# A change to a kernel

A Trainium2 kernel in raw Bass. Each change is traced through the code before it is run; then its result is given, and at the end why.

## The inputs

The reference program's inputs, by name, type and shape:

~~~text
x: float32 [8, 256, 128]
ctx_1024: float32 [8, 256, 128]
mask_BxS_ik0: int32 [8, 256]
mask_Bx1x1xS2_ff0: float32 [8, 1, 1, 256]
L0_ffn_W1: float32 [512, 128]
L0_ffn_b1: float32 [512]
L0_ffn_W2: float32 [128, 512]
L0_ffn_b2: float32 [128]
L1_xattn_Wq: float32 [128, 1024]
L1_xattn_Wkv: float32 [128, 2048]
L1_xattn_Wout: float32 [1024, 128]
L1_xattn_bout: float32 [128]
L1_ffn_bn_gamma: float32 [128]
L1_ffn_bn_beta: float32 [128]
L1_ffn_w_q: float32 [2048, 128]
L1_ffn_keys_p: float32 [8, 32, 2, 128]
L1_ffn_down: float32 [8192, 128]
L1_ffn_up: float32 [8192, 128]
L2_xattn_Wq: float32 [128, 128]
L2_xattn_bq: float32 [128]
L2_xattn_Wk: float32 [128, 128]
L2_xattn_bk: float32 [128]
L2_xattn_Wv: float32 [128, 128]
L2_xattn_bv: float32 [128]
L2_xattn_Wo: float32 [128, 128]
L2_xattn_bo: float32 [128]
L2_ffn_w_red: float32 [128, 16]
L2_ffn_wg: float32 [8, 16]
L2_ffn_W1: float32 [8, 128, 256]
L2_ffn_b1: float32 [8, 256]
L2_ffn_W2: float32 [8, 256, 128]
L2_ffn_b2: float32 [8, 128]
L3_xattn_Wq: float32 [128, 1024]
L3_xattn_Wk: float32 [128, 1024]
L3_xattn_Wv: float32 [128, 1024]
L3_xattn_Wo: float32 [1024, 128]
L3_ffn_gate_w: float32 [8, 128]
L3_ffn_we_gate: float32 [8, 128, 128]
L3_ffn_we_up: float32 [8, 128, 128]
L3_ffn_we_down: float32 [8, 128, 128]
L3_ffn_ws_gate: float32 [256, 128]
L3_ffn_ws_up: float32 [256, 128]
L3_ffn_ws_down: float32 [128, 256]
~~~

## The kernel

This version passes the check below. Parts that the changes do not touch are left out, as marked.

~~~python
from contextlib import ExitStack
import concourse.bass as bass
from concourse import mybir
from concourse.alu_op_type import AluOpType as ALU
ACT = mybir.ActivationFunctionType
AX = mybir.AxisListType.X
F32 = mybir.dt.float32
BF16 = mybir.dt.bfloat16
I32 = mybir.dt.int32
U32 = mybir.dt.uint32
P = 128
D = 128
BATCH, SEQ = 8, 256
TOKENS = BATCH * SEQ
TILES = TOKENS // P
TPB = SEQ // P
HEADS = 16
PAIRS = HEADS // 2
GROUP = 512
GROUPS = TOKENS // GROUP
TPG = GROUP // P
EPS = 1e-5
PENALTY = 1.0e6
RSQRT_SEED = float(0x5F3759DF)
NEWTON = 3
LN_CHAIN = 4 * NEWTON
# ... lines 27 to 30 left out
    layer.ot, layer.km, layer.qt, layer.vc, layer.ctx = c["ot"], c["km"], c["qt"], c["vc"], c["ctx"]
    layer.xn, layer.ln, layer.stat, layer.nat = c["xn"], c["ln"], c["stat"], c["nat"]
    layer.stages = c["stages"]
class Attention:
    def __init__(self, kind, base):
        self.kind = kind
# ... lines 37 to 41 left out
        self.uses = {part: [u for t in range(PAIRS) for slot in "ABC" for u in self.bank_uses(part, t, slot)]
                     for part in ("first", "loop", "last")}
# ... lines 44 to 50 left out
        for part, times in (("pre", 1), ("first", 1), ("loop", BATCH - 2), ("last", 1), ("epi", 1)):
# ... lines 52 to 55 left out
        self.after = {k: base[k] + v * BATCH * PAIRS for k, v in per.items()}
        self.after.update(
# ... lines 58 to 61 left out
            ctx=base["ctx"] + BATCH, xn=base["xn"] + TPB * BATCH, ln=base["ln"] + BATCH,
            stat=base["stat"] + 7 * BATCH, nat=base["nat"] + (BATCH if kind == "raw" else 0),
            stages=base["stages"] + 1, fill=fills, drain=drains)
    def bank_uses(self, part, t, slot):
        before, after = part != "first", part != "last"
# ... lines 67 to 99 left out
    def drained(self, part, b, use, whole=True):
        names = self.uses[part]
        n = self.drain0[part] + sum(self.drains_of(u) for u in names[:names.index(use) + whole])
        return n + (b - 1) * sum(self.drains_of(u) for u in names_loop(self)) if part == "loop" else n
# ... lines 104 to 107 left out
def build(nc, w, out, layers):
    with ExitStack() as ctx:
        def sb(name, shape, dt=F32):
            return ctx.enter_context(nc.sbuf_tensor("sb_" + name, shape, dt))
        def sem(name):
            return ctx.enter_context(nc.semaphore(name))
        x = sb("x", [P, TILES, D])
        xn_all = sb("xn_all", [P, TILES, D])
# ... lines 116 to 122 left out
        mv = sb("mv", [P, TILES, 2])
        veps = sb("veps", [P, TILES])
        vhalf = sb("vhalf", [P, TILES])
        vbits = sb("vbits", [P, TILES], U32)
        c15 = sb("c15", [P, TILES])
        scratch = sb("scratch", [P, 2])
        rstd = sb("rstd", [P, TILES])
        ntmp = sb("ntmp", [P, TILES])
        ctxT_in = sb("ctxT_in", [P, SEQ])
        ctxT = sb("ctxT", [P, SEQ])
        xn = sb("xn", [P, TPB, D])
        xnT = sb("xnT", [P, SEQ])
        QT = sb("QT", [P, PAIRS, SEQ])
        KM = sb("KM", [P, PAIRS, 2, SEQ])
        VP = sb("VP", [P, TPB, HEADS, P])
        both = sb("both", [P, 4096])
# ... lines 139 to 144 left out
        OT = sb("OT", [P, PAIRS, SEQ])
# ... lines 146 to 151 left out
        keymask = xn_all[:].rearrange("p a b -> p (a b)")
# ... lines 153 to 155 left out
        WO3 = sb("WO3", [P, PAIRS, D])
        WQ2, WK2, WV2, WO2 = (sb(n, [P, D]) for n in ("WQ2", "WK2", "WV2", "WO2"))
# ... lines 158 to 164 stand in the diff
        rowpen_ready = sem("rowpen_ready")
        masked = sem("masked")
        w_in = [sem(f"w_in{i}") for i in range(8)]
        ctx_in, nat_in = sem("ctx_in"), sem("nat_in")
# ... lines 169 to 171 left out
        stage_done = sem("stage_done")
        stat_step = sem("stat_step")
        seed_ready = sem("seed_ready")
        newton_step = sem("newton_step")
        xn_ready = sem("xn_ready")
        ctx_ready = sem("ctx_ready")
        fill_done, drain_done = sem("fill_done"), sem("drain_done")
# ... lines 179 to 187 left out
        km_ready = sem("km_ready")
        qt_ready = sem("qt_ready")
# ... lines 190 to 203 stand in the diff
            both=both, KM=KM, VP=VP, stats=stats, mv=mv, veps=veps, vbits=vbits, rstd=rstd,
            onesB=onesB, w_in=w_in, const_in=const_in, stat_step=stat_step,
            seed_ready=seed_ready, newton_step=newton_step, xn_ready=xn_ready, stage_done=stage_done,
            setup_done=setup_done, seed=seed, own_wait=own_wait)
        zero = {k: 0 for k in ("scores", "exp", "rawmax", "negmax", "rinv", "norm", "tp", "pt", "av", "ot",
                               "km", "qt", "vc", "ctx", "xn", "ln", "stat", "nat", "stages", "fill", "drain")}
        kinds = LAYERS
        plan, now = [], zero
        for kind in kinds[:layers]:
# ... lines 213 to 215 left out
        for A in plan:
# ... lines 217 to 223 left out
        ffn = feed_forward(nc, ctx, sb, sem, S, w)
# ... lines 225 to 228 left out
        def _(sp):
# ... lines 230 to 245 left out
            for A in layers_attn:
# ... lines 247 to 250 left out
                with sp.Fori(0, BATCH - 1) as b:
                    sp.wait_ge(ctx_ready, A.ctx + b + 1)
                    sp.dma_start(ctxT_in[:], ctxT_v[:, bass.ts(b + 1, SEQ)]).then_inc(ctx_in, 16)
# ... lines 254 to 256 left out
                if more:
                    sp.wait_ge(ctx_ready, A.ctx + BATCH)
                    sp.dma_start(ctxT_in[:], ctxT_v[:, 0:SEQ]).then_inc(ctx_in, 16)
# ... lines 260 to 265 left out
            for kind, pairs in layer_weights:
                sp.wait_ge(w_in[layer_of[kind]], 16 * (len(pairs) or ffn.n_loads(kind)))
            sp.wait_ge(w_in[1], 16 * ffn.n_loads("ffn0"))
            sp.wait_ge(rowmask_in, 16)
            if len(plan) > layer_of["keys"]:
                sp.wait_ge(keymask_in, 16)
# ... lines 272 to 284 stand in the diff
                    for i in range(TPB):
                        last = pe.transpose(shared[:, i * P:(i + 1) * P], xn[:, i, :], ident[:])
                elif use.startswith("qk"):
                    j = int(use[2:])
                    if j == 0:
                        pe.wait_ge(ctx_ready, A.ctx + (1 if part == "pre" else b + 2))
# ... lines 291 to 295 left out
                elif use == "k":
                    pe.wait_ge(ctx_ready, A.ctx + (1 if part == "pre" else b + 2))
# ... lines 298 to 350 left out
            def weighted(part, b, t):
# ... lines 352 to 363 left out
                for h in range(2):
                    for kt in range(TPB):
                        lo = P if A.causal and kt == 1 else 0
# ... lines 367 to 371 left out
            def step(part, b, t):
                g = PAIRS * b + t
                scores(b, t)
                for use in A.bank_uses(part, t, "A"):
                    put(part, b, use)
                if not known_below(g, 2):
                    weighted(part, b if t >= 2 else b - 1, (t - 2) % PAIRS)
                for use in A.bank_uses(part, t, "B"):
                    put(part, b, use)
                if not known_below(g, 1):
                    transposes(b if t >= 1 else b - 1, (t - 1) % PAIRS)
                for use in A.bank_uses(part, t, "C"):
                    put(part, b, use)
            if A.stages:
                pe.wait_ge(stage_done, A.stages)
# ... lines 387 to 390 left out
                pe.wait_ge(w_in[layer_of[A.kind]], 16 * n)
# ... lines 392 to 397 stand in the diff
                for t in range(PAIRS):
                    step("loop", b, t)
            for t in range(PAIRS):
                step("last", BATCH - 1, t)
            weighted("last", BATCH - 1, PAIRS - 2)
            transposes(BATCH - 1, PAIRS - 1)
# ... lines 404 to 407 left out
        def _(pe):
            for A in plan:
                if isinstance(A, Attention):
                    attention_tensor(pe, A)
                else:
                    ffn.tensor(pe, A)
        def attention_scalar(act, A):
            def take(part, b, use):
# ... lines 416 to 421 stand in the diff
                        act.wait_ge(qt_ready, A.qt + b + 1)
                    act.activation(dst, shared[:, 0:SEQ], ACT.Copy).then_inc(drain_done, 1)
                elif use == "q":
                    if part != "pre":
                        act.wait_ge(qt_ready, A.qt + b + 1)
                    act.activation(qT_next, shared[:, 0:SEQ], ACT.Identity, bias=bq2[:]).then_inc(drain_done, 1)
                elif use == "k":
                    if part != "pre":
                        act.wait_ge(km_ready, A.km + PAIRS * b + PAIRS)
                    act.activation(kT_all, shared[:, 0:SEQ], ACT.Identity, bias=bk2[:]).then_inc(drain_done, 1)
                elif use.startswith("qk"):
                    act.activation(QT[:, int(use[2:]), :], shared[:, 0:SEQ], ACT.Copy,
                                   scale=64 ** -0.5).then_inc(drain_done, 1)
                    for h in range(2):
                        act.activation(KM[64 * h:64 * h + 64, int(use[2:]), h, :],
                                       shared[64 * h:64 * h + 64, SEQ:2 * SEQ], ACT.Copy).then_inc(drain_done, 1)
                elif use == "out":
                    bias = {"rows": bo1, "bias": bo2}.get(A.kind)
                    if bias is None:
                        act.activation(outT[:, 0:SEQ], shared[:, 0:SEQ], ACT.Copy).then_inc(drain_done, 1)
# ... lines 442 to 480 left out
            def step(part, b, t):
                g = PAIRS * b + t
                for use in A.bank_uses(part, t, "A"):
                    take(part, b, use)
                exps(b, t)
                if not known_below(g, 2):
                    heads_out(part, b if t >= 2 else b - 1, (t - 2) % PAIRS)
                for use in A.bank_uses(part, t, "B"):
                    take(part, b, use)
                if not A.wide and (t < 3 or part != "last"):
                    spread_keys(part, b if t < 3 else b + 1, (t + 5) % PAIRS)
                for use in A.bank_uses(part, t, "C"):
                    take(part, b, use)
# ... lines 494 to 515 left out
            for use in A.uses["epi"]:
                take("epi", BATCH, use)
        @block.scalar
        def _(act):
            for A in plan:
                if isinstance(A, Attention):
# ... lines 522 to 528 stand in the diff
                    dve.bn_stats(stats[:, i, :], x[:, TPB * b + i, :]).then_inc(stat_step, 1)
                dve.wait_ge(stat_step, base + 2)
                own_wait(dve)
# ... lines 532 to 538 stand in the diff
                    dve.tensor_scalar(xn[:, i, :], x[:, TPB * b + i, :], mv[:, i, 0:1], rstd[:, i:i + 1],
                                      ALU.subtract, ALU.mult).then_inc(xn_ready, 1)
            def take_context(b):
                dve.wait_ge(ctx_in, 16 * (A.ctx + b + 1))
                dve.tensor_copy(ctxT[:], ctxT_in[:]).then_inc(ctx_ready, 1)
            def take(part, b, use):
# ... lines 545 to 550 stand in the diff
                            "p (h c) -> p h c", h=HEADS), bv2[:].rearrange("p (h c) -> p h c", h=HEADS),
                            ALU.add).then_inc(drain_done, 1)
                elif use.startswith("v"):
                    m = int(use[1:])
                    src = shared[:].rearrange("p (kt pp h c) -> p kt pp h c", kt=TPB, pp=2, h=2)
                    for h in range(2):
                        dst = VP[:, :, 4 * m + h:4 * m + 4:2, 64 * h:64 * h + 64]
                        dve.tensor_copy(dst, src[:, :, :, h, :]).then_inc(drain_done, 1)
                elif use == "back":
                    xb = x[:, bass.ds(TPB * (b - 1), TPB), :]
                    last = dve.tensor_tensor(xb, shared[:, 0:SEQ].rearrange("p (i d) -> p i d", i=TPB), xb, ALU.add)
                    last.then_inc(drain_done, 1)
# ... lines 563 to 604 left out
            def step(part, b, t):
# ... lines 606 to 622 left out
                if t == PAIRS - 1 and more and not A.wide:
                    dve.wait_ge(drain_done, A.drained(part, b, "ln" if A.kind == "raw" else "q"))
# ... lines 625 to 627 left out
                if t == 3 and more and A.wide:
                    dve.wait_ge(fill_done, A.fills(part, b, "qk7"))
                    take_context(b + 1)
                if t == 1 and A.kind == "raw":
                    values_raw(b)
                for use in A.bank_uses(part, t, "B"):
# ... lines 634 to 641 stand in the diff
            dve.wait_ge(zeros_done, A.zeros)
            if A.kind == "rows":
                dve.wait_ge(rowmask_in, 16)
                dve.tensor_scalar(rowpen[:], rowmask[:], -1.0, PENALTY, ALU.add, ALU.mult).then_inc(rowpen_ready, 1)
# ... lines 646 to 654 stand in the diff
                dve.wait_ge(drain_done, A.drained("pre", 0, "ln" if A.kind == "raw" else "q"))
                dve.tensor_copy(QT[:, 0, :], qT_next).then_inc(qt_ready, 1)
            for t in range(PAIRS):
                step("first", 0, t)
            with dve.Fori(1, BATCH - 1) as b:
                for t in range(PAIRS):
                    step("loop", b, t)
            for t in range(PAIRS):
                step("last", BATCH - 1, t)
# ... lines 664 to 669 stand in the diff
            dve.nop().then_inc(stage_done, 1)
# ... lines 671 to 694 stand in the diff
            def step(part, b, t):
                g = PAIRS * b + t
                for qt in range(TPB):
                    keys = P if A.causal and qt == 0 else SEQ
                    pool.wait_ge(rinv_ready, A.rinv + 2 * g + qt + 1)
                    p = PR[:, t % 2, qt, :, 0:keys]
# ... lines 701 to 714 stand in the diff
                for t in range(PAIRS):
                    step("loop", b, t)
            for t in range(PAIRS):
                step("last", BATCH - 1, t)
        def clear(pool, A):
            pool.memset(VP[:], 0.0).then_inc(zeros_done, 1)
            if A.wide:
                pool.memset(KM[:], 0.0).then_inc(zeros_done, 1)
        @block.gpsimd
        def _(pool):
            for A, following in zip(plan, plan[1:] + [None]):
# ... lines 726 to 743 stand in the diff
EXPERTS = 8
CAPACITY = 640
def feed_forward(nc, ctx, sb, sem, S, w):
    x, xn_all, xnT_all, ident, identB = (S[n] for n in ("x", "xn_all", "xnT_all", "ident", "identB"))
    bank, outT, QT, OT, both, KM, VP = (S[n] for n in ("bank", "outT", "QT", "OT", "both", "KM", "VP"))
    stats, mv, veps, vbits, rstd = (S[n] for n in ("stats", "mv", "veps", "vbits", "rstd"))
    onesB, w_in, const_in = S["onesB"], S["w_in"], S["const_in"]
    stat_step, seed_ready, newton_step, xn_ready = (S[n] for n in ("stat_step", "seed_ready", "newton_step", "xn_ready"))
    stage_done, setup_done = S["stage_done"], S["setup_done"]
# ... lines 753 to 764 left out
    bnstats, bnmv = sb("bnstats", [P, GROUPS, 6]), sb("bnmv", [P, 2])
    bn_a, bn_c = sb("bn_a", [P, 1]), sb("bn_c", [P, 1])
    xbT = QT[:, 2, :].rearrange("p (a b) -> p a b", a=2)
    sims = OT[:].rearrange("p a b -> p (a b)").rearrange("p (g n) -> p g n", g=4)
    top = sb("top", [P, 2, 16, TOPK])
# ... lines 770 to 777 stand in the diff
    b2parts = sb("b2parts", [P, 3, D], BF16)
    wredT, wg = sb("wredT", [16, P]), sb("wg", [8, 16])
# ... lines 780 to 786 left out
    before = sb("before", [P, P], BF16)
    lgT = OT[0:8].rearrange("p a b -> p (a b)")
    gt = {n: sb("g_" + n, [P, TILES, EXPERTS]) for n in ("lg", "m8", "e8", "idxf", "oh1", "oh2", "comb", "t1", "pre", "r")}
    idx8 = sb("idx8", [P, TILES, EXPERTS], U32)
    gs = {n: sb("gs_" + n, [P, TILES]) for n in ("z", "zi", "p1", "p2", "den", "di", "w1", "w2")}
# ... lines 792 to 800 stand in the diff
    lnT_done, xnT_ready = sem("lnT_done"), sem("xnT_ready")
    up_done = [sem(f"up_done{i}") for i in range(4)]
# ... lines 803 to 827 left out
    F = Layers()
    F.lnT_done = lnT_done
    lists = {
# ... lines 831 to 834 left out
        "ffn3": ((gateW[:, 1, :], "gateW3"), (WG, "WG"), (WU, "WU"), (WD, "WD"), (SG, "SG"), (SU, "SU"), (SD, "SD"),
                 (before, "before")),
    }
    layer_no = {"ffn0": 1, "ffn1": 3, "ffn2": 5, "ffn3": 7}
    def loads(sp, kind):
        for dst, name in lists[kind]:
# ... lines 841 to 860 stand in the diff
            for i in range(TPG):
                last = pe.transpose(bank[g][:, i * P:(i + 1) * P], xn_all[:, TPG * g + i, :], ident[:])
            last.then_inc(lnT_done, 1)
    def norm_scalar(act, A):
        for g in range(GROUPS):
            act.wait_ge(lnT_done, GROUPS * A.index + g + 1)
            act.activation(xnT_all[:, g * GROUP:(g + 1) * GROUP], bank[g][:], ACT.Copy).then_inc(xnT_ready, 1)
    def back_tensor(pe, A, g, home):
        pe.wait_ge(outT_ready[A.index], g + 1)
        if not known_zero(g):
            pe.wait_ge(added[A.index], g)
        for i in range(TPG):
            last = pe.transpose(home[:, i * P:(i + 1) * P], outT[:, i * P:(i + 1) * P], ident[:])
        last.then_inc(back_done[A.index], 1)
    def out_scalar(act, A, g, home, bias=None):
        act.wait_ge(out_ready[A.index], g + 1)
        if bias is None:
            act.activation(outT[:], home[:], ACT.Copy).then_inc(outT_ready[A.index], 1)
        else:
            act.activation(outT[:], home[:], ACT.Identity, bias=bias).then_inc(outT_ready[A.index], 1)
    def add_vector(dve, A, g, home):
        dve.wait_ge(back_done[A.index], g + 1)
        xg = x[:, bass.ds(TPG * g, TPG), :]
        dve.tensor_tensor(xg, home[:].rearrange("p (i d) -> p i d", i=TPG), xg, ALU.add).then_inc(added[A.index], 1)
    def known_zero(g):
        return isinstance(g, int) and g == 0
    def groups(eng, body):
# ... lines 888 to 893 stand in the diff
        pe.matmul(bank[6][:, 0:2], onesF[:], abssum[:], start=True, stop=True).then_inc(abs_sum, 1)
        norm_tensor(pe, A)
        pe.wait_ge(tern_step, 10)
        def body(g):
            if known_zero(g):
                pe.wait_ge(xnT_ready, GROUPS * A.index + GROUPS)
            for s in range(4):
                if not known_zero(g):
                    pe.wait_ge(act_ready[0], 4 * g - 4 + s + 1)
                pe.matmul(bank[s][:], W1T[:, s * P:(s + 1) * P], xnT_all[:, bass.ts(g, GROUP)],
                          start=True, stop=True).then_inc(up_done[0], 1)
            if not known_zero(g):
                pe.wait_ge(outT_ready[0], g)
            for s in range(4):
                pe.wait_ge(act_ready[0], 4 * g + s + 1)
                last = pe.matmul(bank[4][:], W2T[:, s * P:(s + 1) * P], hidden[:, s, :], start=(s == 0), stop=(s == 3))
            last.then_inc(out_ready[0], 1)
            back_tensor(pe, A, g, bank[5])
        groups(pe, body)
    def scalar0(act, A):
# ... lines 914 to 918 left out
        def body(g):
            for s in range(4):
                act.wait_ge(up_done[0], 4 * g + s + 1)
                if not known_zero(g):
                    act.wait_ge(out_ready[0], g)
                act.activation(hidden[:, s, :], bank[s][:], ACT.Gelu, bias=b1c[:, s:s + 1]).then_inc(act_ready[0], 1)
            if not known_zero(g):
# ... lines 926 to 932 stand in the diff
               .then_inc(scale_ready, 1)
            dve.wait_ge(scale_ready, 1)
            dve.tensor_scalar(neghalf[:], half[:], -0.5, None, ALU.mult).then_inc(scale_ready, 1)
            dve.wait_ge(scale_ready, 2)
            dve.tensor_scalar(half[:], half[:], 0.5, None, ALU.mult).then_inc(scale_ready, 1)
            dve.wait_ge(scale_ready, 3)
            for n, wt in enumerate((W1T, W2T)):
                dve.tensor_scalar(above, wt[:], half[:, n:n + 1], None, ALU.is_gt).then_inc(tern_step, 1)
                dve.tensor_scalar(below, wt[:], neghalf[:, n:n + 1], None, ALU.is_lt).then_inc(tern_step, 1)
                dve.wait_ge(tern_step, 5 * n + 2)
                dve.tensor_tensor(above, above, below, ALU.subtract).then_inc(tern_step, 1)
                dve.wait_ge(tern_step, 5 * n + 3)
                dve.tensor_tensor(below, above, wt[:], ALU.subtract).then_inc(tern_step, 1)
# ... lines 946 to 953 stand in the diff
            step(t, far, t, t)
        with eng.Fori(1, GROUPS - 1) as g:
            for t in range(TPG):
                step(far, far, TPG * g + t, t)
        for t in range(TPG):
            step(far, TPG - 1 - t, TILES - TPG + t, t)
    def weight_bank(t, c):
        return bank[(2, 6)[t % 2] + c // 4][:, (c % 4) * P:(c % 4 + 1) * P]
    def tensor1(pe, A):
# ... lines 963 to 993 left out
        def step(first, last_, i, t):
            if first > 0:
                upper(first - 1, i - 1, t - 1)
            for h in range(PK_HEADS):
                pe.wait_ge(gated_ready, PK_HEADS * i + h + 1)
                if h == 0 and first > 1:
                    pe.wait_ge(mixed, 2 * i - 2)
                for c in range(CHUNKS):
                    last = pe.matmul(weight_bank(t, c), gated[:, h % 4, c * P:(c + 1) * P], ident[:],
                                     is_transpose=True, start=(h == 0 and c % 4 == 0),
                                     stop=(h == PK_HEADS - 1 and c % 4 == 3), skip_group_check=True)
                last.then_inc(wT_done, 1)
                if h == 1 and last_ > 1:
                    similar(first + 2, i + 2, t)
                if h == 3 and last_ > 0:
                    lower(first + 1, i + 1)
# ... lines 1010 to 1014 left out
    def scalar1(act, A):
# ... lines 1016 to 1031 left out
        def step(first, last_, i, t):
            if last_ > 1:
                inputs(first + 2, i + 2, t)
            if last_ > 0:
                copy_sims(first + 1, i + 1, t + 1)
            for half_ in range(2):
                act.wait_ge(up_done[1], 2 * i + half_ + 1)
                if half_ == 0 and first > 1:
                    act.wait_ge(back_done[1], i - 1)
                act.activation(HG[:, t % 2, 4 * half_:4 * half_ + 4, :],
                               bank[4 + half_][:].rearrange("p (c n) -> p c n", c=4), ACT.Gelu).then_inc(act_ready[1], 1)
            for h in range(PK_HEADS):
                n = PK_HEADS * i + h
                act.wait_ge(sum_ready, n + 1)
                if first > 0 or h >= 4:
                    act.wait_ge(wT_done, n - 3)
                act.activation(gated[:, h % 4, :], pairsum[:, h % 4, :], ACT.Sigmoid).then_inc(sig_ready, 1)
# ... lines 1049 to 1052 left out
    def pool1(pool, A):
        def step(first, last_, i, t):
            pool.wait_ge(sims_ready, i + 1)
            s = sims[:, t % 4, :].rearrange("p (h q k) -> p h q k", h=PK_HEADS, q=2)
            for h in range(PK_HEADS):
                if first > 0 or h >= 4:
                    pool.wait_ge(gated_ready, PK_HEADS * i + h - 3)
                dst = pairsum[:, h % 4, :].rearrange("p (i j) -> p i j", i=NK)
                pool.tensor_tensor(dst, s[:, h, 0, :].unsqueeze(2).broadcast_to([P, NK, NK]),
# ... lines 1062 to 1078 stand in the diff
        dve.tensor_tensor(bn_c[:], bnmv[:, 0:1], bn_a[:], ALU.mult).then_inc(bn_step, 1)
        dve.wait_ge(bn_step, 2)
        dve.tensor_tensor(bn_c[:], beta[:], bn_c[:], ALU.subtract).then_inc(bn_ready, 1)
        def choose(i, t):
            dve.wait_ge(sims_ready, i + 1)
            S["own_wait"](dve)
# ... lines 1085 to 1094 left out
            S["own_wait"](dve, 1)
            for h in range(PK_HEADS):
                dve.max(best[:, t % 2, h, :], combos[:, h * 64:(h + 1) * 64]).then_inc(best_done, 1)
        def mix(i, t):
            dve.wait_ge(wT_done, PK_HEADS * i + PK_HEADS)
            dve.wait_ge(act_ready[1], 2 * i + 2)
            for half_ in range(2):
                hg = HG[:, t % 2, 4 * half_:4 * half_ + 4, :]
                wt = bank[(2, 6)[t % 2] + half_][:].rearrange("p (c n) -> p c n", c=4)
                dve.tensor_tensor(hg, wt, hg, ALU.mult).then_inc(mixed, 1)
        def add_tile(i):
            dve.wait_ge(back_done[1], i + 1)
            xi = x[:, bass.ds(i, 1), :].rearrange("p a d -> p (a d)")
            dve.tensor_tensor(xi, bank[1][:, 0:D], xi, ALU.add).then_inc(added[1], 1)
        def step(first, last_, i, t):
            if last_ > 0:
                choose(i + 1, t + 1)
            if first > 0:
                mix(i - 1, t - 1)
            dve.wait_ge(best_done, PK_HEADS * i + PK_HEADS)
            for h in range(PK_HEADS):
                dve.wait_ge(sig_ready, PK_HEADS * i + h + 1)
                dve.scalar_tensor_tensor(out=gated[:, h % 4, :], in0=pairsum[:, h % 4, :],
                                         scalar=best[:, t % 2, h, TOPK - 1:TOPK], in1=gated[:, h % 4, :],
                                         op0=ALU.is_ge, op1=ALU.mult).then_inc(gated_ready, 1)
                if h == 3 and first > 0:
                    add_tile(i - 1)
# ... lines 1122 to 1127 stand in the diff
        for g in range(GROUPS):
            if g == 0:
                pe.wait_ge(xnT_ready, GROUPS * A.index + GROUPS)
# ... lines 1131 to 1134 left out
        pe.wait_ge(lg_ready[k], GROUPS)
# ... lines 1136 to 1144 left out
        for i in range(TILES):
            home = bank[4 + i // 8][:].bitcast(BF16)
# ... lines 1147 to 1161 left out
    def gate_vector(dve, A):
# ... lines 1163 to 1196 left out
        else:
# ... lines 1198 to 1208 left out
            pre = gt["pre"]
# ... lines 1210 to 1224 left out
    def tensor2(pe, A):
# ... lines 1226 to 1238 left out
        def body(g):
# ... lines 1240 to 1259 left out
    def scalar2(act, A):
# ... lines 1261 to 1265 left out
        def body(g):
            for n in range(16):
                act.wait_ge(up_done[2], 16 * g + n + 1)
                if not (known_zero(g) and n < 4):
                    act.wait_ge(gated_done[0], 16 * g + n - 3)
                act.activation(act_ring[:, n % 4, :], bank[n % 4][:], ACT.Gelu, bias=f1b[:, n:n + 1])\
                   .then_inc(act_ready[2], 1)
            act.wait_ge(down_done[0], 16 * g + 16)
            if not known_zero(g):
# ... lines 1275 to 1281 stand in the diff
        dve.tensor_reduce(wnorm[:, 0:1], wsq[:], AX, ALU.add).then_inc(gate_w_step, 1)
        dve.wait_ge(gate_w_step, 3)
# ... lines 1284 to 1287 left out
        dve.tensor_scalar(wgn[:], wg[:], wnorm[:, 3:4], None, ALU.mult).then_inc(gate_w_step, 2)
# ... lines 1289 to 1292 left out
        dve.tensor_tensor(b2pad[:], b2pad[:], b2parts[:, 0, :], ALU.subtract).then_inc(b2_step, 1)
# ... lines 1294 to 1296 left out
        dve.tensor_tensor(b2pad[:], b2pad[:], b2parts[:, 1, :], ALU.subtract).then_inc(b2_step, 1)
# ... lines 1298 to 1303 left out
        def body(g):
            for n in range(16):
                dve.wait_ge(act_ready[2], 16 * g + n + 1)
                if n % 2 == 0:
                    dve.wait_ge(bc_done[0], 8 * g + n // 2 + 1)
                if not (known_zero(g) and n < 4):
# ... lines 1310 to 1317 stand in the diff
            return WG[:, n, :], WU[:, n, :], WD[:, n, :]
        return SG[:, n - EXPERTS, :], SU[:, n - EXPERTS, :], SD[:, n - EXPERTS, :]
    def tensor3(pe, A):
# ... lines 1321 to 1327 left out
        def body(g):
# ... lines 1329 to 1347 left out
    def scalar3(act, A):
# ... lines 1349 to 1351 left out
        def body(g):
            for n in range(UNITS):
                act.wait_ge(up_done[3], UNITS * g + n + 1)
                if not (known_zero(g) and n < 4):
                    act.wait_ge(prod_step, UNITS * g + n - 3)
                act.activation(act_ring[:, n % 4, :], bank[2 * (n % 2)][:], ACT.Silu).then_inc(act_ready[3], 1)
            act.wait_ge(down_done[1], UNITS * g + UNITS)
            if not known_zero(g):
# ... lines 1360 to 1366 stand in the diff
        def body(g):
            for n in range(UNITS):
                dve.wait_ge(act_ready[3], UNITS * g + n + 1)
                if not (known_zero(g) and n < 4):
                    dve.wait_ge(down_done[1], UNITS * g + n - 3)
                up_bank = bank[2 * (n % 2) + 1]
                if n < EXPERTS:
# ... lines 1374 to 1377 left out
                    dve.tensor_tensor(gated_ring[:, n % 4, :], bank[4 + n % 2][:], shared_u[:, n % 4, :],
                                      ALU.mult).then_inc(gated_done[1], 1)
                else:
                    dve.tensor_tensor(gated_ring[:, n % 4, :], up_bank[:], act_ring[:, n % 4, :], ALU.mult)\
# ... lines 1382 to 1389 stand in the diff
    def tensor(pe, A):
        pe.wait_ge(stage_done, A.stages)
        {"ffn0": tensor0, "ffn1": tensor1, "ffn2": tensor2, "ffn3": tensor3}[A.kind](pe, A)
# ... lines 1393 to 1409 stand in the diff
def kernel(**inputs):
# ... lines 1411 to 1423 left out
def lay_out(np, ml_dtypes, **i):
# ... lines 1425 to 1435 left out
    ctx = i["ctx_1024"]
    wkv = i["L1_xattn_Wkv"]
    a = dict(
        x=c(i["x"].reshape(TILES, P, D).transpose(1, 0, 2)),
        ctxT=c(ctx.reshape(TOKENS, D).T),
        ctx=c(ctx.reshape(BATCH, TPB, P, D).transpose(0, 2, 1, 3)),
# ... lines 1442 to 1461 left out
        before=(np.arange(P)[:, None] < np.arange(P)[None, :]).astype(bf),
# ... lines 1463 to 1470 left out
~~~

## The check

Each version is built for the chip and then run in the instruction-level simulator with its race detector on. The run must end, and the outputs must be finite and agree with the reference within bounds. A version can fail by a data race, a semaphore race, a deadlock, NaN or inf, wrong values, a read of memory that it has not written, or a refusal by the build. The simulator fills memory that was never written with NaN and refuses most reads of bytes that still belong to an earlier tile. The race detector takes semaphore waits and drains, with what follows from them, as order. Queue order serves between TensorE's matmuls and transposes, except in the row-tile case below; on another engine it does not order a compute instruction's write after an earlier compute instruction's read, whatever the distance. It also counts as data races, when nothing orders them, two engines on one PSUM bank and 32-partition quadrant, reads included; two matmuls from different row tiles of one tiling mode into one bank and quadrant; and two Pool instructions in which different Q7 cores both read or both write the same 16 partitions, the cores being counted from each operand's start partition. A wait on an engine's compute instruction covers its earlier compute instructions. Most reads of SBUF or PSUM bytes last written under another tensor's name are refused, padding included.

## Change 1, to the kernel above

~~~diff
--- before.py
+++ after.py
@@ -158,7 +158,6 @@
         bq2, bk2, bo2, bo1 = (sb(n, [P, 1]) for n in ("bq2", "bk2", "bo2", "bo1"))
         bv2 = sb("bv2", [P, D])
         bank = [ctx.enter_context(nc.psum_tensor(f"bank{i}", [P, GROUP], F32)) for i in range(8)]
-        shared = bank[7]
         x_in = sem("x_in")
         const_in = sem("const_in")
         rowmask_in, keymask_in = sem("rowmask_in"), sem("keymask_in")
@@ -190,14 +189,14 @@
         vc_ready = sem("vc_ready")
         def own_wait(dve, cell=0):
             dve.memset(scratch[:, cell:cell + 1], 0.0)
-        def seed(dve, variance, n, at):
-            dve.tensor_scalar(veps[:, 0:n], variance, EPS, None, ALU.add).then_inc(stat_step, 1)
-            dve.tensor_scalar(vhalf[:, 0:n], variance, EPS, -0.5, ALU.add, ALU.mult).then_inc(stat_step, 1)
+        def seed(dve, variance, lo, hi, at):
+            dve.tensor_scalar(veps[:, lo:hi], variance, EPS, None, ALU.add).then_inc(stat_step, 1)
+            dve.tensor_scalar(vhalf[:, lo:hi], variance, EPS, -0.5, ALU.add, ALU.mult).then_inc(stat_step, 1)
             dve.wait_ge(stat_step, at + 2)
-            dve.tensor_scalar(vbits[:, 0:n], veps[:, 0:n].bitcast(U32), 1, None,
+            dve.tensor_scalar(vbits[:, lo:hi], veps[:, lo:hi].bitcast(U32), 1, None,
                               ALU.logical_shift_right).then_inc(stat_step, 1)
             dve.wait_ge(stat_step, at + 3)
-            dve.tensor_scalar(rstd[:, 0:n].bitcast(I32), vbits[:, 0:n], -1.0, RSQRT_SEED,
+            dve.tensor_scalar(rstd[:, lo:hi].bitcast(I32), vbits[:, lo:hi], -1.0, RSQRT_SEED,
                               ALU.mult, ALU.add).then_inc(seed_ready, 1)
         S = dict(
             x=x, xn_all=xn_all, xnT_all=xnT_all, ident=ident, identB=identB, bank=bank, outT=outT, QT=QT, OT=OT,
@@ -272,13 +271,22 @@
             sp.wait_ge(stage_done, len(plan))
             sp.dma_start(out, x[:]).then_inc(out_done, 16)
             sp.wait_ge(out_done, 16)
+        def home(A, part, use):
+            return bank[6] if part == "pre" and A.uses["pre"].index(use) % 2 else bank[7]
         def attention_tensor(pe, A):
             WQ, WK, WV, WO = weights.get(A.kind, (None,) * 4)
             def wait_bank(part, b, use):
-                if not (part == "pre" and A.drained(part, b, use, False) == 0):
+                if part == "pre":
+                    k = A.uses["pre"].index(use)
+                    if k >= 2:
+                        pe.wait_ge(drain_done, A.drained("pre", 0, A.uses["pre"][k - 2]))
+                    if use in ("qk0", "q"):
+                        pe.wait_ge(drain_done, A.drained("pre", 0, "ln"))
+                else:
                     pe.wait_ge(drain_done, A.drained(part, b, use, False))
             def put(part, b, use):
                 wait_bank(part, b, use)
+                shared = home(A, part, use)
                 if use == "ln":
                     nxt = 0 if part == "pre" else b + 1
                     pe.wait_ge(xn_ready, A.xn + TPB * nxt + TPB)
@@ -392,6 +400,7 @@
             pe.wait_ge(zeros_done, A.zeros)
             for use in A.uses["pre"]:
                 put("pre", 0, use)
+            pe.wait_ge(drain_done, A.drained("pre", 0, A.uses["pre"][-1]))
             for t in range(PAIRS):
                 step("first", 0, t)
             with pe.Fori(1, BATCH - 1) as b:
@@ -416,6 +425,7 @@
                 if use not in ("ln", "q", "k", "out") and not use.startswith("qk"):
                     return
                 act.wait_ge(fill_done, A.fills(part, b, use))
+                shared = home(A, part, use)
                 if use == "ln":
                     dst = qT_next if A.kind == "raw" else xnT[:]
                     if A.kind == "raw" and part != "pre":
@@ -522,7 +532,11 @@
                     attention_scalar(act, A)
                 else:
                     ffn.scalar(act, A)
-        def attention_vector(dve, A):
+        def start_vector(dve, A):
+            dve.wait_ge(ctx_in, 16 * (A.ctx + 1))
+            dve.tensor_copy(ctxT[:], ctxT_in[:]).then_inc(ctx_ready, 1)
+            attention_vector(dve, A, None, only_stats=True)
+        def attention_vector(dve, A, following, only_stats=False):
             def norm_stats(b):
                 base = A.stat + 7 * b
                 for i in range(TPB):
@@ -532,7 +546,7 @@
                 for i in range(TPB):
                     dve.bn_aggr(mv[:, i, :], stats[:, i, :]).then_inc(stat_step, 1)
                 dve.wait_ge(stat_step, base + 4)
-                seed(dve, mv[:, 0:TPB, 1], TPB, base + 4)
+                seed(dve, mv[:, 0:TPB, 1], 0, TPB, base + 4)
             def normalise(b):
                 dve.wait_ge(newton_step, LN_CHAIN * (A.ln + b + 1))
                 for i in range(TPB):
@@ -545,6 +559,7 @@
                 if not (use == "back" or use in ("v", "v0", "v1", "v2", "v3")):
                     return
                 dve.wait_ge(fill_done, A.fills(part, b, use))
+                shared = home(A, part, use)
                 if use == "v":
                     for kt in range(TPB):
                         dve.tensor_tensor(diagonal(kt), shared[:, kt * D:(kt + 1) * D].rearrange(
@@ -634,8 +649,13 @@
                     take(part, b, use)
                 for use in A.bank_uses(part, t, "C"):
                     take(part, b, use)
+            if only_stats:
+                norm_stats(0)
+                return
             if not A.stages:
                 dve.wait_ge(x_in, 16)
+                start_vector(dve, A)
+            normalise(0)
             if A.kind != "raw":
                 n = {"rows": 5, "bias": 8, "keys": 4}[A.kind]
                 dve.wait_ge(w_in[layer_of[A.kind]], 16 * n)
@@ -646,9 +666,6 @@
                 dve.wait_ge(rowpen_ready, 1)
             if A.kind == "keys":
                 dve.wait_ge(keymask_in, 16)
-            take_context(0)
-            norm_stats(0)
-            normalise(0)
             for use in A.uses["pre"]:
                 take("pre", 0, use)
             if not A.wide:
@@ -664,6 +681,9 @@
             inverses(BATCH - 1, PAIRS - 1)
             copy_pt(BATCH - 1, PAIRS - 2)
             copy_pt(BATCH - 1, PAIRS - 1)
+            if following:
+                dve.wait_ge(drain_done, A.drained("last", BATCH - 1, "back"))
+                ffn.early_stats(dve, following)
             for use in A.uses["epi"]:
                 take("epi", BATCH, use)
             dve.wait_ge(drain_done, A.after["drain"])
@@ -671,24 +691,24 @@
         @block.vector
         def _(dve):
             ffn.setup_vector(dve)
-            for A in plan:
+            for A, following in zip(plan, plan[1:] + [None]):
                 if isinstance(A, Attention):
-                    attention_vector(dve, A)
+                    attention_vector(dve, A, following)
                 else:
-                    ffn.vector(dve, A)
-        def rsqrt(pool, n, ln, rounds=range(NEWTON)):
+                    ffn.vector(dve, A, lambda: following and start_vector(dve, following))
+        def rsqrt(pool, lo, hi, ln, rounds=range(NEWTON)):
             step = LN_CHAIN * ln
             if 0 in rounds:
                 pool.wait_ge(seed_ready, ln + 1)
-            y, a = rstd[:, 0:n], ntmp[:, 0:n]
+            y, a = rstd[:, lo:hi], ntmp[:, lo:hi]
             for k in rounds:
                 if k:
                     pool.wait_ge(newton_step, step + 4 * k)
                 pool.tensor_tensor(a, y, y, ALU.mult).then_inc(newton_step, 1)
                 pool.wait_ge(newton_step, step + 4 * k + 1)
-                pool.tensor_tensor(a, a, vhalf[:, 0:n], ALU.mult).then_inc(newton_step, 1)
+                pool.tensor_tensor(a, a, vhalf[:, lo:hi], ALU.mult).then_inc(newton_step, 1)
                 pool.wait_ge(newton_step, step + 4 * k + 2)
-                pool.tensor_tensor(a, a, c15[:, 0:n], ALU.add).then_inc(newton_step, 1)
+                pool.tensor_tensor(a, a, c15[:, lo:hi], ALU.add).then_inc(newton_step, 1)
                 pool.wait_ge(newton_step, step + 4 * k + 3)
                 pool.tensor_tensor(y, y, a, ALU.mult).then_inc(newton_step, 1)
         def attention_pool(pool, A):
@@ -701,14 +721,12 @@
                     pool.tensor_tensor(p, p, rinv[:, t % 2, qt, :].unsqueeze(2).broadcast_to([P, 2, keys]),
                                        ALU.mult).then_inc(probs_ready, 1)
                 if t < NEWTON and part != "last":
-                    rsqrt(pool, TPB, A.ln + b + 1, [t])
-            if A.stages:
-                pool.wait_ge(stage_done, A.stages)
-            else:
+                    rsqrt(pool, 0, TPB, A.ln + b + 1, [t])
+            if not A.stages:
                 pool.memset(c15[:], 1.5).then_inc(zeros_done, 1)
                 pool.wait_ge(zeros_done, 1)
                 clear(pool, A)
-            rsqrt(pool, TPB, A.ln)
+            rsqrt(pool, 0, TPB, A.ln)
             for t in range(PAIRS):
                 step("first", 0, t)
             with pool.Fori(1, BATCH - 1) as b:
@@ -726,18 +744,17 @@
                 if isinstance(A, Attention):
                     attention_pool(pool, A)
                 else:
-                    ffn.pool(pool, A, rsqrt)
-                    if following:
-                        clear(pool, following)
+                    ffn.pool(pool, A, rsqrt, lambda: following and clear(pool, following))
 class FeedForward:
     def __init__(self, kind, base):
         self.kind = kind
         take_counts(self, base)
         self.index = int(kind[3:])
-        norms = 2 if kind == "ffn1" else 1
+        norms = 3 if kind == "ffn1" else 2
         self.after = dict(base, xn=base["xn"] + TILES, ln=base["ln"] + norms,
-                          stat=base["stat"] + 2 * TILES + 3 + (GROUPS + 4 if norms == 2 else 0),
+                          stat=base["stat"] + 2 * TILES + 6 + (GROUPS + 4 if norms == 3 else 0),
                           stages=base["stages"] + 1)
+EARLY = TILES - TPB
 NE_USED = 1024
 CHUNKS = NE_USED // P
 PK_HEADS, NK, TOPK = 8, 32, 8
@@ -770,8 +787,8 @@
     combos = QT[:, 4:6, :].rearrange("p a b -> p (a b)")
     best = sb("best", [P, 2, PK_HEADS, TOPK])
     pairsum = KM[:].rearrange("p a b c -> p (a b c)").rearrange("p (r n) -> p r n", r=4)
-    gated = VP[:].rearrange("p a b c -> p (a b c)").rearrange("p (r n) -> p r n", r=4)
-    HG = both[:, 0:2048].rearrange("p (r c n) -> p r c n", r=2, c=CHUNKS)
+    gated = both[:].rearrange("p (r n) -> p r n", r=4)
+    HG = xn_all[:].rearrange("p a b -> p (a b)").rearrange("p (r c n) -> p r c n", r=2, c=CHUNKS)
     F1, F2 = sb("F1", [P, EXPERTS, 256]), sb("F2", [P, 16, D])
     f1b = sb("f1b", [P, 16])
     b2pad = sb("b2pad", [P, D])
@@ -792,9 +809,8 @@
     picks = sb("picks", [P, TILES, EXPERTS], BF16)
     parts = QT[:].rearrange("p a b -> p (a b)").bitcast(BF16)[:, 0:TILES * P].rearrange("p (t c) -> p t c", t=TILES)
     gT = sb("gT", [P, TOKENS], BF16)
-    ring = KM[:].rearrange("p a b c -> p (a b c)")
-    act_ring = ring[:, 0:2048].rearrange("p (r n) -> p r n", r=4)
-    gated_ring = ring[:, 2048:4096].rearrange("p (r n) -> p r n", r=4)
+    act_ring = both[:, 0:2048].rearrange("p (r n) -> p r n", r=4)
+    gated_ring = both[:, 2048:4096].rearrange("p (r n) -> p r n", r=4)
     shared_u = VP[:].rearrange("p a b c -> p (a b c)")[:, 0:2048].rearrange("p (r n) -> p r n", r=4)
     abs_ready, abs_sum, scale_ready = sem("abs_ready"), sem("abs_sum"), sem("scale_ready")
     tern_step = sem("tern_step")
@@ -841,20 +857,23 @@
             sp.dma_start(dst if name == "gateW3" else dst[:], w[name]).then_inc(w_in[layer_no[kind]], 16)
     def weights_in(eng, A):
         eng.wait_ge(w_in[layer_no[A.kind]], 16 * len(lists[A.kind]))
-    def norm_vector(dve, A, between=None):
-        for i in range(TILES):
+    def tile_stats(dve, lo, hi, at):
+        for i in range(lo, hi):
             dve.bn_stats(stats[:, i, :], x[:, i, :]).then_inc(stat_step, 1)
-        dve.wait_ge(stat_step, A.stat + TILES)
-        for i in range(TILES):
+        dve.wait_ge(stat_step, at + hi - lo)
+        for i in range(lo, hi):
             dve.bn_aggr(mv[:, i, :], stats[:, i, :]).then_inc(stat_step, 1)
-        dve.wait_ge(stat_step, A.stat + 2 * TILES)
-        S["seed"](dve, mv[:, :, 1], TILES, A.stat + 2 * TILES)
-        if between:
-            between()
-        dve.wait_ge(newton_step, LN_CHAIN * (A.ln + 1))
-        for i in range(TILES):
-            dve.tensor_scalar(xn_all[:, i, :], x[:, i, :], mv[:, i, 0:1], rstd[:, i:i + 1],
-                              ALU.subtract, ALU.mult).then_inc(xn_ready, 1)
+        dve.wait_ge(stat_step, at + 2 * (hi - lo))
+        S["seed"](dve, mv[:, lo:hi, 1], lo, hi, at + 2 * (hi - lo))
+    def early_stats(dve, A):
+        tile_stats(dve, 0, EARLY, A.stat)
+    def norm_vector(dve, A):
+        tile_stats(dve, EARLY, TILES, A.stat + 2 * EARLY + 3)
+        for n, (lo, hi) in enumerate(((0, EARLY), (EARLY, TILES))):
+            dve.wait_ge(newton_step, LN_CHAIN * (A.ln + n + 1))
+            for i in range(lo, hi):
+                dve.tensor_scalar(xn_all[:, i, :], x[:, i, :], mv[:, i, 0:1], rstd[:, i:i + 1],
+                                  ALU.subtract, ALU.mult).then_inc(xn_ready, 1)
     def norm_tensor(pe, A):
         for g in range(GROUPS):
             pe.wait_ge(xn_ready, A.xn + TPG * (g + 1))
@@ -888,6 +907,14 @@
         body(0)
         with eng.Fori(1, GROUPS) as g:
             body(g)
+    def with_adds(dve, A, home, body, before_last):
+        def step(g):
+            if not known_zero(g):
+                add_vector(dve, A, g - 1, home)
+            body(g)
+        groups(dve, step)
+        before_last()
+        add_vector(dve, A, GROUPS - 1, home)
     def tensor0(pe, A):
         pe.wait_ge(setup_done, 2)
         pe.wait_ge(abs_ready, 2)
@@ -926,7 +953,7 @@
                 act.wait_ge(back_done[0], g)
             out_scalar(act, A, g, bank[4], b2c[:])
         groups(act, body)
-    def vector0(dve, A):
+    def vector0(dve, A, before_last):
         def ternary():
             dve.wait_ge(abs_sum, 1)
             dve.tensor_scalar(half[:], bank[6][:, 0:2], 1.0 / (512 * D), 1e-8, ALU.mult, ALU.max)\
@@ -946,8 +973,9 @@
                 dve.wait_ge(tern_step, 5 * n + 4)
                 dve.tensor_tensor(wt[:], wt[:], below, ALU.add).then_inc(tern_step, 1)
                 dve.wait_ge(tern_step, 5 * n + 5)
-        norm_vector(dve, A, ternary)
-        groups(dve, lambda g: add_vector(dve, A, g, bank[5]))
+        norm_vector(dve, A)
+        ternary()
+        with_adds(dve, A, bank[5], lambda g: None, before_last)
     def steps1(eng, step):
         far = TILES
         for t in range(TPG):
@@ -1062,17 +1090,17 @@
                                    s[:, h, 1, :].unsqueeze(1).broadcast_to([P, NK, NK]), ALU.add)\
                     .then_inc(sum_ready, 1)
         steps1(pool, step)
-    def vector1(dve, A):
+    def vector1(dve, A, before_last):
         norm_vector(dve, A)
         dve.wait_ge(xnT_ready, GROUPS * A.index + GROUPS)
         for g in range(GROUPS):
             dve.bn_stats(bnstats[:, g, :], xnT_all[:, g * GROUP:(g + 1) * GROUP]).then_inc(stat_step, 1)
-        at = A.stat + 2 * TILES + 3
+        at = A.stat + 2 * TILES + 6
         dve.wait_ge(stat_step, at + GROUPS)
         dve.bn_aggr(bnmv[:], bnstats[:].rearrange("p g s -> p (g s)")).then_inc(stat_step, 1)
         dve.wait_ge(stat_step, at + GROUPS + 1)
-        S["seed"](dve, bnmv[:, 1:2], 1, at + GROUPS + 1)
-        dve.wait_ge(newton_step, LN_CHAIN * (A.ln + 2))
+        S["seed"](dve, bnmv[:, 1:2], 0, 1, at + GROUPS + 1)
+        dve.wait_ge(newton_step, LN_CHAIN * (A.ln + 3))
         weights_in(dve, A)
         dve.tensor_tensor(bn_a[:], rstd[:, 0:1], gamma[:], ALU.mult).then_inc(bn_step, 1)
         dve.wait_ge(bn_step, 1)
@@ -1122,6 +1150,7 @@
         choose(0, 0)
         steps1(dve, step)
         mix(TILES - 1, TPG - 1)
+        before_last()
         add_tile(TILES - 1)
     def gate_tensor(pe, A):
         k = A.index - 2
@@ -1275,7 +1304,7 @@
                 act.wait_ge(back_done[2], g)
             act.activation(outT[:], bank[6][:], ACT.Copy).then_inc(outT_ready[2], 1)
         groups(act, body)
-    def vector2(dve, A):
+    def vector2(dve, A, before_last):
         weights_in(dve, A)
         dve.tensor_tensor(wsq[:], wg[:], wg[:], ALU.mult).then_inc(gate_w_step, 1)
         dve.wait_ge(gate_w_step, 1)
@@ -1310,8 +1339,7 @@
                     dve.wait_ge(down_done[0], 16 * g + n - 3)
                 dve.tensor_tensor(gated_ring[:, n % 4, :], bank[4 + n // 2 % 2][:], act_ring[:, n % 4, :],
                                   ALU.mult).then_inc(gated_done[0], 1)
-            add_vector(dve, A, g, bank[7])
-        groups(dve, body)
+        with_adds(dve, A, bank[7], body, before_last)
     UNITS = EXPERTS + 2
     def unit_weights(n):
         if n < EXPERTS:
@@ -1360,7 +1388,7 @@
                 act.wait_ge(back_done[3], g)
             act.activation(outT[:], bank[6][:], ACT.Copy).then_inc(outT_ready[3], 1)
         groups(act, body)
-    def vector3(dve, A):
+    def vector3(dve, A, before_last):
         weights_in(dve, A)
         norm_vector(dve, A)
         gate_vector(dve, A)
@@ -1382,8 +1410,7 @@
                        .then_inc(prod_step, 1)
                     dve.wait_ge(prod_step, UNITS * g + n + 1)
                     dve.nop().then_inc(gated_done[1], 1)
-            add_vector(dve, A, g, bank[7])
-        groups(dve, body)
+        with_adds(dve, A, bank[7], body, before_last)
     def setup_vector(dve):
         dve.memset(onesB[:], 1.0).then_inc(setup_done, 1)
         dve.memset(onesF[:], 1.0).then_inc(setup_done, 1)
@@ -1393,17 +1420,19 @@
     def scalar(act, A):
         act.wait_ge(stage_done, A.stages)
         {"ffn0": scalar0, "ffn1": scalar1, "ffn2": scalar2, "ffn3": scalar3}[A.kind](act, A)
-    def vector(dve, A):
-        {"ffn0": vector0, "ffn1": vector1, "ffn2": vector2, "ffn3": vector3}[A.kind](dve, A)
+    def vector(dve, A, before_last):
+        {"ffn0": vector0, "ffn1": vector1, "ffn2": vector2, "ffn3": vector3}[A.kind](dve, A, before_last)
         dve.wait_ge(added[A.index], TILES if A.kind == "ffn1" else GROUPS)
         dve.nop().then_inc(stage_done, 1)
-    def pool(pool_, A, rsqrt):
+    def pool(pool_, A, rsqrt, clear_next):
+        rsqrt(pool_, 0, EARLY, A.ln)
+        rsqrt(pool_, EARLY, TILES, A.ln + 1)
         pool_.wait_ge(stage_done, A.stages)
-        rsqrt(pool_, TILES, A.ln)
+        clear_next()
         if A.kind == "ffn1":
-            rsqrt(pool_, 1, A.ln + 1)
+            rsqrt(pool_, 0, 1, A.ln + 2)
             pool1(pool_, A)
-        pool_.wait_ge(stage_done, A.stages + 1)
+    F.early_stats = early_stats
     F.n_loads = lambda kind: len(lists[kind])
     F.loads, F.setup_vector, F.tensor, F.scalar, F.vector, F.pool = loads, setup_vector, tensor, scalar, vector, pool
     return F
~~~

### Trace

1. The hunks, in order.
   - The name `shared = bank[7]` goes.
   - `seed` takes `lo, hi` in place of `n`.
   - New `home(A, part, use)`: in part "pre", odd uses go to bank 6 and even ones to bank 7. `wait_bank` for "pre" waits on use k-2 of `drain_done`, plus "ln" for "qk0" and "q". PE gains one wait after the pre uses.
   - ACT and DVE `take` read `home`.
   - `start_vector` does the first context copy and the statistics early, inside the preceding feed-forward. `take_context(0)` and `norm_stats(0)` leave their old place.
   - `early_stats` runs over tiles 0 to 13 before the "epi" uses. `rsqrt` takes `lo, hi`.
   - Attention Pool loses its `stage_done` wait. The feed-forward Pool clears VP/KM early and loses its last `stage_done` wait.
   - Constants: norms 2 or 3, stat +6, `EARLY` = 14.
   - `gated` moves to `both`, `HG` to `xn_all`, and the rings to `both`.
   - `norm_vector` is split. `with_adds` moves the last add after `before_last()`.

2. Statistics counts. `tile_stats(0,14)` adds 14+14 increments and `seed` 3, giving 31. The second call starts at `A.stat + 2 * EARLY + 3` = +31 and adds 2+2+3 = 7, giving 38. `after` has `2 * TILES + 6` = 38. In ffn1, 4+1+3 = 8 more matches `GROUPS + 4`, and `at` starts at +38. The chains use `A.ln`, `A.ln+1` and `A.ln+2`, and DVE waits `LN_CHAIN * (A.ln + 3)` for the third. The counts agree.

3. Does `early_stats` read x tiles still to be added? "back" in the last part has b = 7 and writes `TPB * (b - 1)` = tiles 12 and 13. DVE waits for `drained("last", 7, "back")`, then reads 0 to 13. Tiles 14 and 15 come with "epi", and their statistics run after `drain_done` reaches `A.after["drain"]`. The same-engine read-after-write that the Trainium skill (the VectorE page) warns of is covered by these waits.

4. Order of `with_adds`. The old sequence is body0, add0, body1, add1, body2, add2, body3, add3. The new one is body0, add0+body1, add1+body2, add2+body3, `before_last`, add3. The sequence is identical apart from the insertion, so no new cycle with PE arises. In `Fori`, g-1 starts at 0 and waits `back_done` 1, which is right.

5. `start_vector` inside ffn0: `norm_stats(0)` reads tiles 0 and 1, written by add 0. DVE's `back_done` wait for 3 follows PE's `added` wait for 2, so add 0 has completed. The context for the next layer is loaded by SP after `ctx_ready` reaches `A.ctx + BATCH`, so `ctx_in` can be met. Pool's next `rsqrt` waits for `seed_ready`. `mv` and `rstd` cells 0 and 1 were last read by the normalising operations, whose `xn_ready` PE has consumed before `back_done`. These close.

6. Early clear. Pool waits `stage_done` for `A.stages`, then zeroes VP, and KM if the following layer is wide. `gated` and the two rings have left these buffers. `shared_u` remains in VP, but it belongs to ffn3, which is last, with `following` None. `pairsum` remains in KM for ffn1. The weight and bias names suggest the plan order raw, rows, bias, keys; the layer after ffn1 would then be "bias", which has q and k uses and no KM clear. `hidden`, `above` and `below` are defined in left-out lines, so nothing is decided there. `HG` fits: 2*8*128 = 2048 = 16*128 elements of `xn_all`, and its first writes come after PE's transposes of `xn_all`, through `up_done`.

7. Now the two pre banks. Before, each pre use waited for all earlier drains, so at most one use was being drained. `drain_done` could then be incremented by both ACT and DVE and still name one definite event. Now use k waits only for `A.drained("pre", 0, A.uses["pre"][k - 2])`, while use k-1 may already be filled and in its drain.

8. Do uses k-2 and k-1 ever go to different engines? ACT takes "ln", "q", "k" and "qk*", while DVE takes "v" and "v0" to "v3". For a wide layer, "qk" adds 3 increments (one QT copy, two KM copies) and "v0" adds 2 (h = 0, 1). The exact list of `uses["pre"]` is left out. However, the printed `put` has "qk0" wait for `ctx_ready` and no other "qk" do so. The value matmuls read the same ctxT, which suggests they follow "qk0". So a pre list holding ACT-drained uses and then DVE-drained ones is what the printed lines point to.

9. By hand, let the last qk be use m, ending at count N+3, with v0 = m+1 ending at N+5 and v1 = m+2.
   - PE fills qk(m), then v0 in the other bank once the count reaches N (use m-1).
   - ACT passes its `fill_done` wait for m and starts three activations. DVE passes its wait for m+1 and starts two copies. Nothing orders ACT and DVE here.
   - PE's put of v1 waits `drain_done` >= N+3. The intended meaning is three ACT increments. One from ACT and two from DVE also give N+3.
   - PE may then write v1 into the bank of m while ACT still reads that bank for its KM halves.

10. Does another wait close it? The added wait for "ln" applies only to "qk0" and "q". The wait after the loop, `drained("pre", 0, A.uses["pre"][-1])`, comes after every put. `fill_done` is PE's own output and does not hold PE. Nothing printed closes it.

11. Could the list avoid the pattern? If all v uses stood before "ln", "qk0" would wait for the total through "ln". Even there, the k-2 wait for the last v could be met by ln's ACT increment instead of DVE's, although the second wait restores the data order. For the bias layer, if its pre uses are ln, q and k alone, ACT drains them all in order, so it closes. For a wide layer, mixed engines on the count with two uses in flight remain under either order.

12. Another user of the count in pre: DVE's wait for `drained("pre", 0, "q")` in the bias layer. If v follows k, v was filled only after q had drained, so it is met properly. Bank 6 itself is free at pre, since PE waits for `stage_done`. The final pre wait protects the later uses of bank 6.

13. Weighing. The count, add-order and buffer-move changes hold in the printed lines. The fault to expect is the `drain_done` wait with a k-2 threshold, which ACT and DVE increments can meet in different mixes. Its consequence, PE writing a bank that ACT still reads, would be a data race on some schedules. The ambiguous wait is there on every schedule, so a semaphore race is forecast first. The remaining doubt is the unprinted pre order.

Verdict before the run: it fails with a semaphore race (chance of passing: 27 in 100).

### Result

The version failed with a semaphore race.

~~~text
SemaphoreRace: DVE (I-8847) increments semaphore 126:drain_done from 20 to 21 and is not ordered after PE (I-981)'s wait for it >= 20, which can be met by Activation (I-5766) (incremented it to 18), Activation (I-5767) (incremented it to 19), Activation (I-5768) (incremented it to 20) and also by Activation (I-5766) (incremented it to 18), Activation (I-5767) (incremented it to 19) and this update: on hardware the wait may pass after either.
~~~

## Trying a fix

Steps 7 to 9 found this fault: PE's `wait_ge(drain_done, 20)` is the k-2 wait of `wait_bank`, ACT's 18, 19 and 20 are the three copies of one qk use, and DVE's 21 is the first copy of the following v use. One repair is to order one engine's drain increments after the other's.

~~~diff
--- before.py
+++ after.py
@@ -274,4 +274,7 @@
         def home(A, part, use):
             return bank[6] if part == "pre" and A.uses["pre"].index(use) % 2 else bank[7]
+        def in_turn(eng, A, part, use):
+            if part == "pre" and A.uses["pre"].index(use):
+                eng.wait_ge(drain_done, A.drained("pre", 0, use, False))
         def attention_tensor(pe, A):
             WQ, WK, WV, WO = weights.get(A.kind, (None,) * 4)
@@ -426,4 +429,5 @@
                     return
                 act.wait_ge(fill_done, A.fills(part, b, use))
+                in_turn(act, A, part, use)
                 shared = home(A, part, use)
                 if use == "ln":
@@ -560,4 +564,5 @@
                     return
                 dve.wait_ge(fill_done, A.fills(part, b, use))
+                in_turn(dve, A, part, use)
                 shared = home(A, part, use)
                 if use == "v":
~~~

Each pre drain now starts after all earlier pre drains, so every increment beyond a threshold follows the increments that the threshold counts. PE may still fill one bank while the other is drained. No count changes. The old version ordered these drains through the fills, so the new waits should close no cycle. The remaining risk is a second fault in the moved buffers or early clears, whose other users are partly left out. Chance of passing: 77 in 100.

The patched version passed the check.

The run confirms that ordering each pre drain after all earlier ones clears the message; the patched version was not run on a chip. The patch cures the fault and keeps the two banks, so PE may still fill one while the other is drained. It gives up the overlap of an ACT drain with a DVE drain. Where one engine drains two uses in a row the added wait is not needed. That the counts belong to a qk use and a v use is likely but not shown, since the pre list is left out and the message names no use. The early clears and moved buffers are covered only by the whole run.

## Why change 1 failed

The check lists the semaphore race. An increment that a wait did not count is safe when it is ordered after the wait, or after the increments that the wait counted; here it was ordered after neither. Before the change PE filled a use only after every earlier drain, so no later drain could stand in.

A chip could be harmed too, if a DVE increment stands in while the last ACT copy still reads the bank: the Trainium skill's PSUM page says a TensorE write beside a ScalarE read in one bank and quadrant raises `PSUM_COLLISION` and mostly gives the reader wrong data.

The trace in hindsight. The forecast was right. Steps 7 to 9 decided it: threshold k-2 with ACT and DVE both incrementing.

Step 9's placing, "let the last qk be use m" with v0 next, does not fit. With ln (1 increment) and the first qk (3) on top of the raw layer's 16, the message's 20 is the end of the first qk, not of the last one. From 17 = 16 + 1, no qk and no v came before, so v0 follows the first qk and the list interleaves them. That split takes the count as starting at 16, with the raw layer first in the plan. The non-wide code treats "raw" as one of its kinds, which fits step 6's suggested order with raw first.

Step 8's picture of ACT-drained uses and then DVE-drained ones was a guess on the left-out `uses["pre"]`; step 12 assumes a like order (v after k) for the non-wide layers, which the results do not test by themselves. Step 6 left `hidden`, `above` and `below` open; the patched version passed with the early clears in place.

The failing run settles step 13's doubt as far as it matters: a DVE increment can come early enough to stand in for an ACT one. It does not give the full pre order. The passing run shows that the two banks need not go: it is enough that the drains follow one another.

To carry over. When a change lets two buffers be in flight where one was, check each wait on a counter whose increments are not ordered among themselves, as when two engines raise it: an increment from the newer use that could stand in for one that the threshold counts must be ordered after the wait, or after the increments that the threshold counts.
